# A change to a kernel

A Trainium2 kernel in raw Bass. Each change is traced through the code before it is run; then its result is given, and at the end why.

## The inputs

From the reference program:

~~~python
kernel_name = 'mk_seq_postln_d2_jaxref_r8_4cc7a8'
~~~

The reference program's inputs, by name, type and shape:

~~~text
L0_attn_hidden_states: float32 [1, 2048, 128]
L0_attn_qkv_w: float32 [384, 128]
L0_attn_q_norm_w: float32 [128]
L0_attn_k_norm_w: float32 [128]
L0_attn_lr_proj_w: float32 [12, 128]
L0_attn_lr_proj_b: float32 [12]
L0_attn_w0: float32 [4, 64, 32]
L0_attn_w1: float32 [4, 32, 64]
L0_attn_w2: float32 [4, 64, 32]
L0_ffn_router_w: float32 [8, 128]
L0_ffn_W1: float32 [8, 128, 512]
L0_ffn_b1: float32 [8, 512]
L0_ffn_W2: float32 [8, 512, 128]
L0_ffn_b2: float32 [8, 128]
L1_attn_Wq: float32 [128, 1024]
L1_attn_Wk: float32 [128, 1024]
L1_attn_Wv: float32 [128, 1024]
L1_attn_Wo: float32 [1024, 128]
L1_attn_bo: float32 [128]
L1_ffn_router_DE: float32 [128, 8]
L1_ffn_w1_eDF: float32 [8, 128, 352]
L1_ffn_w3_eDF: float32 [8, 128, 352]
L1_ffn_w2_eFD: float32 [8, 352, 128]
L1_ffn_ws1_DF: float32 [128, 352]
L1_ffn_ws3_DF: float32 [128, 352]
L1_ffn_ws2_FD: float32 [352, 128]
~~~

## The kernel

This version passes the check below. Parts that the changes do not touch are left out, as marked.

~~~python
from contextlib import ExitStack
import numpy as np
import concourse.bass as bass
import concourse.mybir as mybir
F32 = mybir.dt.float32
F32R = mybir.dt.float32r
BF16 = mybir.dt.bfloat16
I32 = mybir.dt.int32
U32 = mybir.dt.uint32
ALU = mybir.AluOpType
ACT = mybir.ActivationFunctionType
AX = mybir.AxisListType
P = 128
LN_EPS = 1e-5
TILE = 256
TP = TILE // P
CREDIT = 1000
class Tick:
    def __init__(self, counter, value, loop=None):
        self.counter, self.value, self.loop = counter, value, loop
# ... lines 21 to 26 left out
        self.book, self.name, self.n = book, name, n
# ... lines 28 to 38 left out
class Counter:
    def __init__(self, book, name, step, credit=CREDIT):
        self.book, self.name, self.step = book, name, step
# ... lines 42 to 46 left out
    def mark(self, instruction):
        instruction.then_inc(self.sem, self.step)
        self.count += self.step
        return Tick(self, self.count, self.book.loop)
class Queue:
    def __init__(self, book, name, engine):
        self.book, self.name, self.engine = book, name, engine
        self.counter = Counter(book, f"done_{name}", 1)
        self.seen = {}
    def wait(self, *ticks):
        for t in ticks:
            if t is None:
                continue
            loop, value = t.loop, t.value
            if loop is not None and not loop.open:
                value += (loop.n - 1) * loop.per(t.counter)
                loop = None
            key = (t.counter, loop)
            if self.seen.get(key, -1) >= value:
                continue
            self.seen[key] = value
            if loop is None:
                self.engine.wait_ge(t.counter.sem, value)
            else:
                self.engine.wait_ge(t.counter.sem, loop.index * loop.per(t.counter) + value)
    def done(self, instruction):
        return self.counter.mark(instruction)
class Book:
    def __init__(self, nc, ctx, known):
        self.nc, self.ctx, self.known, self.found = nc, ctx, known, {}
        self.counters, self.loop, self.events = [], None, {}
# ... lines 78 to 80 left out
    def dma(self, name, credit=CREDIT):
        return Counter(self, name, 16, credit)
    def run(self, name, n, body):
        loop = Loop(self, name, n)
        for q in self.queues:
            q.seen = {k: v for k, v in q.seen.items() if k[1] is None}
        with self.nc.Fori(0, n, 1) as i:
            loop.index, self.loop = i, loop
            self.events[name] = {}
            body(i)
        self.loop = None
        loop.close()
        for q in self.queues:
            q.seen = {k: v for k, v in q.seen.items() if k[1] is None}
def bcast(ap, shape):
    return ap.to_broadcast(list(shape))
class Net:
    def __init__(self, nc, ctx, known, io):
        self.nc, self.ctx, self.io = nc, ctx, io
        self.book = Book(nc, ctx, known)
        self.PE, self.A, self.V, self.G, self.S = self.book.queues
        self.psum = ctx.enter_context(nc.psum_tensor("psum", [P, 8, 512], F32))
        self.scratch = None
    def note(self, key, tick):
        book = self.book
        book.events[book.loop.name][key] = tick
        book.found[("event", book.loop.name, key)] = (tick.counter.name, tick.value - tick.loop.start[tick.counter])
    def prev(self, key):
        book, loop = self.book, self.book.loop
        if ("event", loop.name, key) not in book.known:
            return None
        name, offset = book.known[("event", loop.name, key)]
        counter = next(c for c in book.counters if c.name == name)
        return Tick(counter, loop.start[counter] + offset - loop.per(counter), loop)
# ... lines 115 to 118 left out
    def sb(self, name, shape, dt=F32, ctx=None):
        return (ctx or self.ctx).enter_context(self.nc.sbuf_tensor(name, shape, dt))
class Carry:
    def __init__(self, n, name):
        self.n, self.name, self.now = n, name, {}
    def get(self, key):
        if key in self.now:
            return self.now[key]
        if self.n.book.loop is not None:
            return self.n.prev(key)
        return self.n.book.events.get(self.name, {}).get(key)
# ... lines 130 to 134 left out
    def loop(self, count, body):
# ... lines 136 to 142 left out
def constants(n):
    nc, G = n.nc, n.G
    n.ident = n.sb("ident", [P, P])
# ... lines 146 to 148 left out
    n.before = n.sb("before", [P, P])
    n.eps = n.sb("eps", [P, 4])
# ... lines 151 to 154 left out
    G.wait(ts[-1])
    def keep(t, pattern, base, mult, op=ALU.is_ge, fill=0.0):
        k = G.done(nc.gpsimd.affine_select(out=t, in_=t, pattern=pattern, compare_op=op, fill=fill, base=base,
                                           channel_multiplier=mult))
        G.wait(k)
# ... lines 160 to 167 left out
    n.e_less = n.sb("e_less", [P, 8])
    n.steps = n.sb("steps", [P, 16])
    n.count = n.sb("count", [P, 24])
    for t, step, base in ((n.e_less, 1, -8), (n.steps, TILE, 0), (n.count, 1, 0)):
        i32 = n.sb(f"i32_{base}_{step}", [P, t.shape[1]], I32)
        k = G.done(nc.gpsimd.iota(i32[:, :], pattern=[[step, t.shape[1]]], base=base, channel_multiplier=0))
        G.wait(k)
        n.t_const = G.done(nc.gpsimd.tensor_copy(t[:, :], i32[:, :]))
HEADS, DH, HID, CHUNK = 4, 32, 64, 256
TPC = CHUNK // P
# ... lines 178 to 198 stand in the diff
        N0 = sb("N0", [P, 129])
        aI = sb("aI", [P, len(NS), P])
        wraw = sb("wraw", [P, 3, P])
        lraw = sb("lraw", [12, P])
        w02 = sb("w02", [HID, 2, HEADS, DH])
        nw = sb("nw", [P, 2, P])
        lb = sb("lb", [P, 12])
        d_w = n.book.dma("ttt_weights")
        for dst, src in (
            (wraw[:, :, :], io["L0_attn_qkv_w"].rearrange("(a p) d -> p a d", p=P)),
# ... lines 209 to 212 left out
            (nw[:, 0, :], io["L0_attn_q_norm_w"].rearrange("(a d) -> a d", a=1).to_broadcast([P, P])),
            (nw[:, 1, :], io["L0_attn_k_norm_w"].rearrange("(a d) -> a d", a=1).to_broadcast([P, P])),
# ... lines 215 to 226 left out
        t_wT = A.done(nc.scalar.activation(lwT[:, :], ps[:, 0, 384:396], ACT.Copy))
# ... lines 228 to 232 left out
        t_lb = V.done(nc.vector.tensor_scalar(lb[:, :], lb[:, :], BASE_LR_INV, None, ALU.add))
# ... lines 234 to 237 left out
        def row_norms(w, t_in, out, t_free):
            A.wait(t_in, t_free)
            t_sq = A.done(nc.scalar.activation(sqw[:, :, :], w[:, :, :], ACT.Square))
            PE.wait(t_sq, n.t_b3)
            t_s = PE.done(nc.tensor.matmul(ps[:, 3, 0:2 * HID], n.blocks[:, :], sqw[:, 0:2, :], start=True, stop=True))
            V.wait(t_sq)
            t_r = V.done(nc.vector.tensor_reduce(rs[:, 0:1], sqw[:, 2, :], AX.X, ALU.add))
            A.wait(t_s, t_r)
            t1 = A.done(nc.scalar.activation(out[:, 0:2 * HID], ps[:, 3, 0:2 * HID], ACT.Sqrt))
            return A.done(nc.scalar.activation(out[:, 128:129], rs[:, 0:1], ACT.Sqrt)), t1
        def blocks_of(t_w, t_free):
            V.wait(t_w, t_free)
            t_wb = V.done(nc.vector.tensor_tensor(
                WB[:, :, :, :], bcast(Wc[:, :, :].unsqueeze(2), [P, 3, HEADS, HID]),
                bcast(n.mask4[:, :, :].unsqueeze(1), [P, 3, HEADS, HID]), ALU.mult))
            PE.wait(t_wb)
            for g in range(2):
                t = PE.done(nc.tensor.transpose(ps[:, 7, g * P:(g + 1) * P],
                                                WB[:, 2, 2 * g:2 * g + 2, :].rearrange("p a b -> p (a b)"), n.ident[:, :]))
            A.wait(t, t_free)
            return t_wb, A.done(nc.scalar.activation(W1T[:, :, :].rearrange("p a b -> p (a b)"), ps[:, 7, 0:256], ACT.Copy))
        n.t_b3 = None
        V.wait(t_Wc)
# ... lines 261 to 413 stand in the diff
                                                 W1T[:, g, :], start=(g == 0), stop=(g == 1)))
            V.wait(k)
            yc = y_all[:, bass.ds(c * TPC, TPC), :]
            t_y = V.done(nc.vector.tensor_tensor(yc, ps[:, 2, 0:256].rearrange("p (a b) -> p a b", a=TPC),
                                                 x_all[:, bass.ds(c * TPC, TPC), :], ALU.add))
            V.wait(t_y)
# ... lines 420 to 455 stand in the diff
                    for t in range(TPC):
                        k = nc.tensor.matmul(ps[h * DH:(h + 1) * DH, 3, m * HID:(m + 1) * HID],
                                             lhs[:, t, h * DH:(h + 1) * DH], rhs[:, t * 256 + h * HID:t * 256 + (h + 1) * HID],
# ... lines 459 to 466 stand in the diff
            t = V.done(nc.vector.tensor_reduce(fn[:, :], sqw[:, :, :], AX.X, ALU.add))
            PE.wait(t)
            t = PE.done(nc.tensor.matmul(ps[:, 3, 256:259], n.blocks[:, :], fn[:, :], start=True, stop=True))
            A.wait(t)
            t = A.done(nc.scalar.activation(fn[:, :], ps[:, 3, 256:259], ACT.Sqrt))
            V.wait(t)
            t = V.done(nc.vector.tensor_scalar(fn[:, :], fn[:, :], 1e-7, None, ALU.add))
            V.wait(t)
            t = V.done(nc.vector.reciprocal(fn[:, :], fn[:, :]))
# ... lines 476 to 482 stand in the diff
            A.wait(k01)
            for m, rows in ((0, ps[0:HID, 4, 0:P]), (1, ps[HID:P, 4, 0:P]), (2, ps[0:HID, 6, 0:P])):
                if m == 2:
# ... lines 486 to 491 stand in the diff
                for m in range(3):
                    PE.wait(tXT[m])
                    tA[m] = PE.done(nc.tensor.matmul(ps[:, 4 + m, 0:P], XT[:, m, :], XT[:, m, :], start=True, stop=True))
                for m in range(3):
                    V.wait(tA[m])
                    tAb[m] = V.done(nc.vector.tensor_tensor(Ab[:, m, :], ps[:, 4 + m, 0:P], n.blocks[:, :], ALU.mult))
                for m in range(3):
                    PE.wait(tAb[m])
# ... lines 500 to 505 stand in the diff
                for m in range(3):
                    PE.wait(tG[m], tX[m])
                    k = nc.tensor.matmul(ps[:, 4 + m, 256:256 + HID], Gm[:, m, :], X[:, m, :], start=True, stop=True)
                    if not last:
                        k = nc.tensor.matmul(ps[0:HID, 4 + m, 384:512], X[:, m, :], Gm[:, m, :], start=True, stop=True)
                    k = PE.done(k)
                    if not last:
# ... lines 513 to 518 stand in the diff
            t_r, _ = row_norms(Wn, t_Wn, NR, None)
            V.wait(t_r, t_N0)
            t = V.done(nc.vector.tensor_scalar(NR[:, :], NR[:, :], 1e-5, None, ALU.add))
            V.wait(t)
            t = V.done(nc.vector.reciprocal(NR[:, :], NR[:, :]))
            V.wait(t)
            t = V.done(nc.vector.tensor_tensor(NR[:, :], NR[:, :], N0[:, :], ALU.mult))
# ... lines 526 to 541 stand in the diff
        t = n.V.done(n.nc.vector.bn_stats(stats[:, i, :], y_all[:, i, :]))
    return t
def layer_norm(n, y_all, stats, t_stats, out):
    nc, V, A = n.nc, n.V, n.A
    NT = y_all.shape[1]
    mv, sd = n.mv, n.sd
    V.wait(t_stats)
    for i in range(NT):
        t = V.done(nc.vector.bn_aggr(mv[:, i, :], stats[:, i, :]))
    A.wait(t)
    t = A.done(nc.scalar.activation(sd[:, :], mv[:, :, 1:2].rearrange("p a b -> p (a b)"), ACT.Sqrt, bias=n.eps[:, 1:2]))
    V.wait(t)
    t = V.done(nc.vector.reciprocal(sd[:, :], sd[:, :]))
# ... lines 555 to 559 left out
def transpose_all(n, x_all, xT, t_x, banks=(0, 1)):
    nc, PE, A = n.nc, n.PE, n.A
    PE.wait(t_x)
    free = [None] * len(banks)
    for g in range(x_all.shape[1] // 4):
        k = g % len(banks)
        PE.wait(free[k])
        for i in range(4):
            t = PE.done(nc.tensor.transpose(n.psum[:, banks[k], i * P:(i + 1) * P], x_all[:, 4 * g + i, :], n.ident[:, :]))
        A.wait(t)
        free[k] = A.done(nc.scalar.activation(xT[:, g * 512:(g + 1) * 512], n.psum[:, banks[k], :], ACT.Copy))
    return free[k]
def router(n, xT, rT, t_in, bank):
    nc, PE = n.nc, n.PE
    E = rT.shape[1]
    PE.wait(t_in)
    NT = xT.shape[1] // P
# ... lines 577 to 579 left out
def top_one(n, sb, logits, t_logits):
    nc, V, G = n.nc, n.V, n.G
    NT, E = logits.shape[1:]
# ... lines 583 to 598 left out
def capacity(n, sb, logits, mx, hot, t_mx, t_hot, cap):
    nc, V, A, PE = n.nc, n.V, n.A, n.PE
    NT, E = hot.shape[1:]
    ps = n.psum
# ... lines 603 to 620 left out
    t_hb = V.done(nc.vector.tensor_copy(hotb[:, :, :], hot[:, :, :]))
# ... lines 622 to 631 left out
    for i in range(NT):
# ... lines 633 to 643 left out
        PE.wait(t, t_hb)
# ... lines 645 to 661 left out
def dispatch(n, sb, hot, t_hot, tiles, bank, slots, experts):
    nc, V, PE = n.nc, n.V, n.PE
    NT, E = hot.shape[1:]
    ps = n.psum
# ... lines 666 to 681 left out
    src, d = 0, 1
    while d < NT:
# ... lines 684 to 687 left out
        src, d = 1 - src, 2 * d
# ... lines 689 to 717 left out
def scatter(n, rows, x_all, slots, t_in, name):
    n.G.wait(*t_in)
# ... lines 720 to 723 left out
def gather_add(n, rows, got, slots, t_in, name, base, y_all, stats):
    n.G.wait(*t_in)
    NT = got.shape[1]
# ... lines 727 to 736 left out
class Tiles:
    def __init__(self, n, sb, name, x_rows, y_rows, bank_in, bank_out):
        self.n, self.c = n, Carry(n, name)
        self.x_rows, self.y_rows = (r.rearrange("(t p) d -> p t d", p=P) for r in (x_rows, y_rows))
        self.xt, self.xT, self.yT, self.yt = (sb("tile_" + a, [P, 2, TILE]) for a in ("x", "xT", "yT", "y"))
        self.bank_in, self.bank_out = bank_in, bank_out
        self.d_x = [n.book.dma(f"{name}_x{u}") for u in range(2)]
        self.d_y = [n.book.dma(f"{name}_y{u}") for u in range(2)]
    def load(self, t, u):
        n, c = self.n, self.c
        n.S.wait(c.get(f"in{u}"))
# ... lines 748 to 757 left out
    def turn_out(self, t, u):
# ... lines 759 to 764 left out
        n.A.wait(k, c.get(f"st{u}"))
        k = n.A.done(n.nc.scalar.activation(self.yt[:, u, :], n.psum[:, self.bank_out, TILE:2 * TILE], ACT.Copy))
        c.put("out_free", k)
        n.S.wait(k)
        c.put(f"st{u}", self.d_y[u].mark(n.nc.sync.dma_start(
            self.y_rows[:, bass.ds(t * TP, TP), :], self.yt[:, u, :].rearrange("p (a d) -> p a d", a=TP))))
    def run(self, tiles, experts, prepare_up, prepare_down, up, down):
        def step(t, s, load=True, prep=True, out=True, dn=True):
            if prep:
                e = expert(t + 1)
                self.turn_in(1 - s)
                prepare_up(e, 1 - s)
            if load:
                self.load(t + 3, 1 - s)
            up(s)
            if out:
                self.turn_out(t - 2, s)
            if dn:
                down(1 - s)
            if prep:
                prepare_down(e, 1 - s)
        def expert(t):
            return self.n.nc.vector.value_load(experts[0:1, bass.ds(t, 1)], min_val=0, max_val=self.n.experts - 1)
        for u in range(2):
            self.load(u, u)
        self.turn_in(0)
        e = expert(0)
        prepare_up(e, 0)
        prepare_down(e, 0)
        self.load(2, 0)
        step(0, 0, out=False, dn=False)
        step(1, 1, out=False)
        pairs = (tiles - 6) // 2
        self.c.loop(pairs, lambda i: [step(2 * i + 2 + u, u) for u in range(2)])
        for t in range(2 * pairs + 2, tiles + 2):
            if t < tiles:
                step(t, t % 2, t + 3 < tiles, t + 1 < tiles)
            else:
                self.turn_out(t - 2, t % 2)
                if t == tiles:
                    down(1 - t % 2)
        return [self.c.get(f"st{u}") for u in range(2)]
def relu_experts(n, x_all, y_all, stats, t_x):
    nc, io, PE, A, V, G, S, ps = n.nc, n.io, n.PE, n.A, n.V, n.G, n.S, n.psum
    E, _, F = io["L0_ffn_W1"].shape
    FC = F // P
    NT = x_all.shape[1]
    cap = -(-NT * P * 5 // (4 * E))
    tiles = n.tiles
    with ExitStack() as mem:
        sb = lambda name, shape, dt=F32: n.sb("r_" + name, shape, dt, mem)
# ... lines 816 to 823 left out
        d_s, d_w = n.book.dma("relu_small"), n.book.dma("relu_weights")
        for dst, src in ((rraw[:, :], io["L0_ffn_router_w"]), (b1raw[:, :], io["L0_ffn_b1"]), (b2raw[:, :], io["L0_ffn_b2"])):
            t_s = d_s.mark(nc.sync.dma_start(dst, src))
        for dst, src in ((W1[:, :].rearrange("p (e f) -> p e f", e=E), io["L0_ffn_W1"].rearrange("e p f -> p e f")),
                         (W2[:, :].rearrange("p (g d) -> p g d", d=P), io["L0_ffn_W2"].rearrange("e (c p) d -> p (e c) d", p=P))):
# ... lines 829 to 854 left out
        get, put = tl.c.get, tl.c.put
        S.wait(t_sc)
# ... lines 857 to 866 left out
        def up(u):
            PE.wait(get(f"xT{u}"), get(f"W1{u}"), get(f"h{u}"))
# ... lines 869 to 886 left out
        t_st = tl.run(tiles, experts, prepare_up, prepare_down, up, down)
# ... lines 888 to 891 left out
def softmax_attention(n, x_all, y_all, stats, t_x):
    nc, io, PE, A, V, G, S, ps = n.nc, n.io, n.PE, n.A, n.V, n.G, n.S, n.psum
    NT = x_all.shape[1]
    T = NT * P
    D = 64
    QT = 512
    NU = T // QT
    pairs = io["L1_attn_Wq"].shape[1] // (2 * D)
    scale = 1.0 / float(np.sqrt(D))
# ... lines 901 to 903 left out
    with ExitStack() as mem:
        sb = lambda name, shape, dt=F32: n.sb("a_" + name, shape, dt, mem)
        xT = sb("xT", [P, T])
# ... lines 907 to 924 left out
        def get(key):
            if key in state:
                return state[key]
            if n.book.loop is not None:
                return n.prev(key)
            return n.book.events.get("heads", {}).get(key)
# ... lines 931 to 935 left out
        def load_qkv(pair, par):
            cols = slice(pair * P, (pair + 1) * P) if isinstance(pair, int) else bass.ds(pair * P, P)
            S.wait(get(f"Wq{par}"), get(f"Wk{par}"), get(f"Wv{par}"))
# ... lines 939 to 943 left out
        def load_o(pair, par):
            rows = slice(pair * P, (pair + 1) * P) if isinstance(pair, int) else bass.ds(pair * P, P)
            S.wait(get(f"Wo{par}"))
            put(f"do{par}", d_o[par].mark(nc.sync.dma_start(Wo[:, par, :], io["L1_attn_Wo"][rows, :])))
        def keys_job(par, qt, h, bank):
# ... lines 949 to 957 left out
            G.wait(k, get(f"K{par}"), get("pool_last"))
# ... lines 959 to 971 left out
        def queries_job(par, u, qt, h, bank):
# ... lines 973 to 981 left out
            G.wait(k, get("pool_last"))
# ... lines 983 to 1025 left out
        def weigh(step, par, u, kc):
# ... lines 1027 to 1042 left out
            for q, at, key, op in ((V, slice(POOL, 2 * QT), "addv", nc.vector.tensor_tensor),
                                   (G, slice(0, POOL), "addg", nc.gpsimd.tensor_tensor)):
                q.wait(get(f"exp{buf}"), get(f"{key}"), get(f"sums{u}") if kc == 1 else None)
# ... lines 1046 to 1060 left out
        def reciprocal_job(u, part, bank):
            at = slice(part * P, (part + 1) * P)
# ... lines 1063 to 1085 left out
        A.wait(t_b, t_x)
        t_y = A.done(nc.scalar.activation(y_all[:, :, :], bcast(bo[:, :].unsqueeze(2), [P, NT, P]), ACT.Copy))
        t_xT = transpose_all(n, x_all, xT, t_x, (0, 1, 2, 3))
        PE.wait(t_xT)
# ... lines 1090 to 1102 left out
        ready = dict(state)
# ... lines 1104 to 1106 left out
        def body(i, last):
            units = 2 * NU
            for g in range(units):
# ... lines 1110 to 1112 left out
                ga, gq = ((g + 1) // NU) % 2, (g + 1) % NU
# ... lines 1114 to 1160 left out
        S.wait(ready["dq0"])
# ... lines 1162 to 1171 left out
        for part in range(4):
# ... lines 1173 to 1175 left out
        for qt in range(NU):
# ... lines 1177 to 1179 left out
            at = slice(4 * qt, 4 * qt + 4)
# ... lines 1181 to 1187 left out
def gated_experts(n, x_all, y_all, stats, t_x):
    nc, io, PE, A, V, G, S, ps = n.nc, n.io, n.PE, n.A, n.V, n.G, n.S, n.psum
    E, _, F = io["L1_ffn_w1_eDF"].shape
    FC = -(-F // P)
    FP, FL = FC * P, F - (FC - 1) * P
    NT = x_all.shape[1]
    tiles = n.tiles
    QT = 512
    with ExitStack() as mem:
        sb = lambda name, shape, dt=F32: n.sb("g_" + name, shape, dt, mem)
# ... lines 1198 to 1206 left out
        for part in (w2v[lo:P, :, FC - 1, :], ws2[lo:P, FC - 1, :], ws13[:, :, F:FP], w13s[:, :, :, F:FP]):
            t_pad = V.done(nc.vector.memset(part, 0.0))
        d_w = [n.book.dma(f"gated_weights{i}") for i in range(3)]
        S.wait(t_pad)
        full = (FC - 1) * P
        t_w = [None] * 3
        for part, dst, src in (
            (0, rT[:, :], io["L1_ffn_router_DE"]),
            (1, ws13[:, 0, 0:F], io["L1_ffn_ws1_DF"]), (1, ws13[:, 1, 0:F], io["L1_ffn_ws3_DF"]),
            (1, ws2[:, 0:FC - 1, :], io["L1_ffn_ws2_FD"][0:full, :].rearrange("(c p) d -> p c d", p=P)),
            (1, ws2[0:FL, FC - 1, :], io["L1_ffn_ws2_FD"][full:F, :]),
            (2, w13[:, :, 0, :], io["L1_ffn_w1_eDF"].rearrange("e p f -> p e f")),
# ... lines 1219 to 1224 left out
        xT = sb("xT", [P, NT * P])
        xg = sb("xg", [P, NT, P])
        with ExitStack() as tmp:
            tb = lambda name, shape, dt=F32: n.sb("gr_" + name, shape, dt, tmp)
            gate = tb("gate", [P, NT])
            t_xT = transpose_all(n, x_all, xT, t_x)
# ... lines 1231 to 1235 left out
            G.wait(t)
# ... lines 1237 to 1240 left out
        sg = sb("sg", [P, FC, QT])
        hh = sb("hh", [P, FC, QT])
        def shared(i):
            PE.wait(n.prev("t"), n.prev("h"))
# ... lines 1245 to 1249 left out
            for c in range(FC):
                A.wait(ks[c], n.prev("h"))
# ... lines 1252 to 1255 left out
                V.wait(k, ks[FC + c], n.prev("down"))
                k = V.done(nc.vector.tensor_tensor(hh[:, c, :], ps[:, 3 + c, :], sg[:, c, :], ALU.mult))
            n.note("h", k)
            PE.wait(k, n.prev("y"))
# ... lines 1260 to 1265 left out
            at = bass.ds(i * 4, 4)
# ... lines 1267 to 1270 left out
        sig = sb("sig", [P, FC * TILE])
# ... lines 1272 to 1274 left out
        get, put = tl.c.get, tl.c.put
        S.wait(t_sc)
# ... lines 1277 to 1283 left out
        def up(u):
            PE.wait(get(f"xT{u}"), get(f"w13{u}"), get("gated"))
            hp = ps[:, 0:6, :].rearrange("p b t -> p (b t)")
            at = [3 * u * 512 + b * TILE for b in range(6)]
# ... lines 1288 to 1305 left out
        t_st = tl.run(tiles, experts, prepare_up, prepare_down, up, down)
# ... lines 1307 to 1309 left out
def program(nc, known, io, out, debug=None, start=0):
    with ExitStack() as ctx:
        n = Net(nc, ctx, known, io)
        NT = io["L0_attn_hidden_states"].shape[1] // P
# ... lines 1314 to 1317 left out
        x_all = n.sb("x_all", [P, NT, P])
        y_all = n.sb("y_all", [P, NT, P])
        stats = n.sb("stats", [P, NT, 6])
        n.mv = n.sb("mv", [P, NT, 2])
        n.sd = n.sb("sd", [P, NT])
        n.x_rows = [nc.dram_tensor(f"x_rows{i}", (n.tiles * TILE, P), F32, kind="Internal").ap() for i in range(2)]
        n.y_rows = [nc.dram_tensor(f"y_rows{i}", (n.tiles * TILE, P), F32, kind="Internal").ap() for i in range(2)]
        n.G.wait(n.t_const)
        zero = n.sb("zero", [P, P])
        t = n.G.done(nc.gpsimd.memset(zero[:, :], 0.0))
        d_z = n.book.dma("zero_rows")
        n.A.wait(t)
        for i in range(2):
            n.t_zero = d_z.mark(nc.scalar.dma_start(n.x_rows[i].rearrange("(t p) d -> p t d", p=P),
                                                    bcast(zero[:, :].unsqueeze(1), [P, n.tiles * TP, P])))
        d_in = n.book.dma("x_in")
        src = io["L0_attn_hidden_states"] if not start else debug["x"]
        t_in = d_in.mark(nc.sync.dma_start(x_all[:, :, :], src.rearrange("b (t p) d -> p (b t) d", p=P)))
        n.V.wait(t_in)
        d = n.book.dma("dbg")
        def dump(name, src, t):
            if debug and name in debug:
# ... lines 1340 to 1346 stand in the diff
        n.settle()
        if start < 2:
            t = relu_experts(n, x_all, y_all, stats, t_in)
            t_in = layer_norm(n, y_all, stats, t, x_all)
            dump("x2", x_all, t_in)
        if start < 3:
            t = softmax_attention(n, x_all, y_all, stats, t_in)
            t_in = layer_norm(n, y_all, stats, t, x_all)
            dump("x3", x_all, t_in)
        t = gated_experts(n, x_all, y_all, stats, t_in)
        t_in = layer_norm(n, y_all, stats, t, x_all)
        n.S.wait(t_in, n.t_zero)
        n.S.wait(d.mark(nc.sync.dma_start(out.rearrange("b (t p) d -> p (b t) d", p=P), x_all[:, :, :])))
        return n.book.found
_INS = ['L0_attn_hidden_states', 'L0_attn_qkv_w', 'L0_attn_q_norm_w', 'L0_attn_k_norm_w', 'L0_attn_lr_proj_w',
# ... lines 1362 to 1365 left out
def kernel(**inputs):
# ... lines 1367 to 1370 left out
    for _ in range(2):
        nc = _bacc.Bacc("TRN2", target_bir_lowering=False, num_devices=1)
        io = {name: nc.dram_tensor(f"in_{name}_dram", arrays[f"in_{name}_dram"].shape, F32, kind="ExternalInput").ap()
# ... lines 1374 to 1378 left out
~~~

## The check

Each version is built for the chip and then run in the instruction-level simulator with its race detector on. The run must end, and the outputs must be finite and agree with the reference within bounds. A version can fail by a data race, a semaphore race, a deadlock, NaN or inf, wrong values, a read of memory that it has not written, or a refusal by the build. The simulator fills memory that was never written with NaN and refuses most reads of bytes that still belong to an earlier tile.

## Change 1, to the kernel above

~~~diff
--- before.py
+++ after.py
@@ -178,21 +178,15 @@
 BASE_LR_INV = float(np.log(np.expm1(0.001)))
 NS = ((4.0848, -6.8946, 2.927), (3.9505, -6.3029, 2.6377), (3.7418, -5.5913, 2.3037),
       (2.8769, -3.1427, 1.2046), (2.8366, -3.0525, 1.2012))
-def ttt_attention(n, x_all, y_all, stats):
+def ttt_attention(n, x_all, y_all, stats, t_x):
     nc, io, PE, A, V, G, S, ps = n.nc, n.io, n.PE, n.A, n.V, n.G, n.S, n.psum
     NT = x_all.shape[1]
     NC = NT // TPC
     with ExitStack() as mem:
         sb = lambda name, shape, dt=F32: n.sb("t_" + name, shape, dt, mem)
-        qT = sb("qT", [P, NT * P])
-        kT = sb("kT", [P, NT * P])
-        vT = sb("vT", [P, NT * P])
-        kl0 = sb("kl0", [P, NT, P])
-        kl2 = sb("kl2", [P, NT, P])
-        vl1 = sb("vl1", [P, NT, P])
+        xT = sb("xT", [P, NT * P])
         wT = sb("wT", [P, 384])
         lwT = sb("lwT", [P, 12])
-        lr = sb("lr", [P, NT * 12])
         Wc = sb("Wc", [P, 3, HID])
         WB = sb("WB", [P, 3, HEADS, HID])
         W1T = sb("W1T", [P, 2, P])
@@ -261,153 +255,142 @@
         A.wait(t_w)
         t_N0, _ = row_norms(Wc, t_Wc, N0, None)
         t_WB, t_W1T = blocks_of(t_Wc, None)
-        xs = sb("xs", [P, TPC, P])
-        xT = sb("xT", [P, TPC * P])
+        t_xT = transpose_all(n, x_all, xT, t_x, (4, 5, 6))
+        PE.wait(t_xT, t_wT)
+        for i in range(NT):
+            k = PE.done(nc.tensor.matmul(ps[:, 2, i * 12:(i + 1) * 12], xT[:, i * P:(i + 1) * P], lwT[:, :], start=True, stop=True))
+        z, s_, w_, w2_, ac, lr = (sb(a, [P, NT * 12]) for a in ("z", "s_", "w_", "w2_", "ac", "lr"))
+        V.wait(k, t_lb)
+        t_z = V.done(nc.vector.tensor_tensor(z[:, :].rearrange("p (a b) -> p a b", a=NT),
+                                             ps[:, 2, 0:NT * 12].rearrange("p (a b) -> p a b", a=NT),
+                                             bcast(lb[:, :].unsqueeze(1), [P, NT, 12]), ALU.add))
+        V.wait(t_z)
+        t = V.done(nc.vector.scalar_tensor_tensor(s_[:, :], z[:, :], -1.0, z[:, :], ALU.mult, ALU.min))
+        A.wait(t)
+        t = A.done(nc.scalar.activation(s_[:, :], s_[:, :], ACT.Sigmoid))
+        V.wait(t)
+        t = V.done(nc.vector.tensor_scalar(w_[:, :], s_[:, :], -1.0, 2.0, ALU.mult, ALU.add))
+        V.wait(t)
+        t = V.done(nc.vector.reciprocal(w_[:, :], w_[:, :]))
+        V.wait(t)
+        t = V.done(nc.vector.tensor_tensor(w_[:, :], w_[:, :], s_[:, :], ALU.mult))
+        V.wait(t)
+        t = V.done(nc.vector.tensor_tensor(w2_[:, :], w_[:, :], w_[:, :], ALU.mult))
+        V.wait(t)
+        t = V.done(nc.vector.tensor_scalar(ac[:, :], w2_[:, :], 1.0 / 17, None, ALU.mult))
+        for k in (15, 13, 11, 9, 7, 5, 3):
+            V.wait(t)
+            t = V.done(nc.vector.scalar_tensor_tensor(ac[:, :], ac[:, :], 1.0 / k, w2_[:, :], ALU.add, ALU.mult))
+        V.wait(t)
+        t = V.done(nc.vector.scalar_tensor_tensor(ac[:, :], ac[:, :], 1.0, w_[:, :], ALU.add, ALU.mult))
+        V.wait(t)
+        t = V.done(nc.vector.tensor_scalar(ac[:, :], ac[:, :], 2.0, None, ALU.mult))
+        V.wait(t)
+        t_lr = V.done(nc.vector.scalar_tensor_tensor(lr[:, :], z[:, :], 0.0, ac[:, :], ALU.max, ALU.add))
+        xTs = sb("xTs", [P, CHUNK])
         sq = sb("sq", [P, TPC, 256])
         qw = sb("qw", [P, TPC, 256])
         vv = sb("vv", [P, TPC, P])
         ss = sb("ss", [P, 4])
         s2 = sb("s2", [P, 16])
-        z = sb("z", [P, 24])
-        s_ = sb("s_", [P, 24])
-        w_ = sb("w_", [P, 24])
-        w2_ = sb("w2_", [P, 24])
-        ac = sb("ac", [P, 24])
-        d_x = n.book.dma("ttt_x")
-        x_rows = io["L0_attn_hidden_states"].rearrange("b (t p) d -> p (b t) d", p=P)
-        def project(c):
-            S.wait(n.prev("x"))
-            t_x = d_x.mark(nc.sync.dma_start(xs[:, :, :], x_rows[:, bass.ds(c * TPC, TPC), :]))
-            PE.wait(t_x, n.prev("xT"))
-            for t in range(TPC):
-                k = PE.done(nc.tensor.transpose(ps[:, 0, t * P:(t + 1) * P], xs[:, t, :], n.ident[:, :]))
-            n.note("x", k)
-            A.wait(k, n.prev("xT_sb"))
-            k = A.done(nc.scalar.activation(xT[:, :], ps[:, 0, 0:256], ACT.Copy))
-            n.note("xT", k)
-            PE.wait(k, n.prev("qk"), n.prev("v"), n.prev("lr"), t_wT)
-            for t in range(TPC):
-                lhs = xT[:, t * P:(t + 1) * P]
-                nc.tensor.matmul(ps[:, 1, t * 256:(t + 1) * 256], lhs, wT[:, 0:256], start=True, stop=True)
-                nc.tensor.matmul(ps[:, 2, t * P:(t + 1) * P], lhs, wT[:, 256:384], start=True, stop=True)
-                k = PE.done(nc.tensor.matmul(ps[:, 3, t * 12:(t + 1) * 12], lhs, lwT[:, :], start=True, stop=True))
-            n.note("xT_sb", k)
-            qk = ps[:, 1, :]
-            A.wait(k, n.prev("sq2"))
-            t_sq = A.done(nc.scalar.activation(sq[:, :, :].rearrange("p a b -> p (a b)"), qk, ACT.Square))
-            V.wait(t_sq, n.prev("qkv_t"), n.prev("lrs"))
-            t_qw = V.done(nc.vector.tensor_tensor(qw[:, :, :].rearrange("p a (m d) -> p a m d", m=2),
-                                                  qk.rearrange("p (a m d) -> p a m d", a=TPC, m=2),
-                                                  bcast(nw[:, :, :].unsqueeze(1), [P, TPC, 2, P]), ALU.mult))
-            n.note("qk", t_qw)
-            t_ss = V.done(nc.vector.tensor_reduce(ss[:, :], sq[:, :, :].rearrange("p a (m d) -> p (a m) d", m=2),
-                                                  AX.X, ALU.add))
-            A.wait(t_qw, t_ss)
-            t_sq2 = A.done(nc.scalar.activation(sq[:, :, :], qw[:, :, :], ACT.Square))
-            V.wait(t_sq2)
-            t_s2 = V.done(nc.vector.tensor_reduce(s2[:, :], sq[:, :, :].rearrange("p a (h d) -> p (a h) d", d=DH),
-                                                  AX.X, ALU.add))
-            n.note("sq2", t_s2)
-            A.wait(t_s2)
-            A.done(nc.scalar.activation(ss[:, :], ss[:, :], ACT.Sqrt, bias=n.eps[:, 0:1], scale=1.0 / P))
-            t_n2 = A.done(nc.scalar.activation(s2[:, :], s2[:, :], ACT.Sqrt))
-            V.wait(t_n2)
-            t = V.done(nc.vector.reciprocal(ss[:, :], ss[:, :]))
-            V.wait(t)
-            rb = bcast(ss[:, :].unsqueeze(2), [P, 4, 4])
-            s2v = s2[:, :].rearrange("p (g h) -> p g h", h=4)
-            t = V.done(nc.vector.tensor_tensor(s2v, s2v, rb, ALU.mult))
-            V.wait(t)
-            t = V.done(nc.vector.tensor_scalar(s2[:, :], s2[:, :], 1e-5, None, ALU.add))
-            V.wait(t)
-            t = V.done(nc.vector.reciprocal(s2[:, :], s2[:, :]))
-            V.wait(t)
-            t = V.done(nc.vector.tensor_tensor(s2v, s2v, rb, ALU.mult))
-            V.wait(t)
-            qwh = qw[:, :, :].rearrange("p a (h d) -> p (a h) d", d=DH)
-            t_qk = V.done(nc.vector.tensor_tensor(qwh, qwh, bcast(s2[:, :].unsqueeze(2), [P, 16, DH]), ALU.mult))
-            t_z = V.done(nc.vector.tensor_tensor(z[:, :].rearrange("p (a b) -> p a b", a=TPC),
-                                                 ps[:, 3, 0:24].rearrange("p (a b) -> p a b", a=TPC),
-                                                 bcast(lb[:, :].unsqueeze(1), [P, TPC, 12]), ALU.add))
-            n.note("lr", t_z)
-            V.wait(t_z)
-            t = V.done(nc.vector.scalar_tensor_tensor(s_[:, :], z[:, :], -1.0, z[:, :], ALU.mult, ALU.min))
-            A.wait(t)
-            t = A.done(nc.scalar.activation(s_[:, :], s_[:, :], ACT.Sigmoid))
-            V.wait(t)
-            t = V.done(nc.vector.tensor_scalar(w_[:, :], s_[:, :], -1.0, 2.0, ALU.mult, ALU.add))
-            V.wait(t)
-            t = V.done(nc.vector.reciprocal(w_[:, :], w_[:, :]))
-            V.wait(t)
-            t = V.done(nc.vector.tensor_tensor(w_[:, :], w_[:, :], s_[:, :], ALU.mult))
-            V.wait(t)
-            t = V.done(nc.vector.tensor_tensor(w2_[:, :], w_[:, :], w_[:, :], ALU.mult))
-            V.wait(t)
-            t = V.done(nc.vector.tensor_scalar(ac[:, :], w2_[:, :], 1.0 / 17, None, ALU.mult))
-            for k in (15, 13, 11, 9, 7, 5, 3):
+        qTs, kTs, vTs = (sb(a, [P, CHUNK]) for a in ("qTs", "kTs", "vTs"))
+        k0s, k2s, v1s = (sb(f"{a}s", [P, TPC, P]) for a in ("k0", "k2", "v1"))
+        def project(c, ev, prev, t_bank, t_used):
+            def turn():
+                G.wait(prev("used_xT"), t_xT)
+                ev["xTs"] = G.done(nc.gpsimd.tensor_copy(xTs[:, :], xT[:, bass.ds(c * CHUNK, CHUNK)]))
+            def products():
+                PE.wait(ev["xTs"], t_wT, *t_bank())
+                for t in range(TPC):
+                    lhs = xTs[:, t * P:(t + 1) * P]
+                    k1 = PE.done(nc.tensor.matmul(ps[:, 1, t * 256:(t + 1) * 256], lhs, wT[:, 0:256], start=True, stop=True))
+                    k2 = PE.done(nc.tensor.matmul(ps[:, 2, t * P:(t + 1) * P], lhs, wT[:, 256:384], start=True, stop=True))
+                ev["used_xT"] = k2
+                A.wait(k1, prev("s2"))
+                ev["sq"] = A.done(nc.scalar.activation(sq[:, :, :].rearrange("p a b -> p (a b)"), ps[:, 1, :], ACT.Square))
+                A.wait(k2, prev("turned"), prev("scaled"))
+                ev["vv"] = A.done(nc.scalar.activation(vv[:, :, :].rearrange("p a b -> p (a b)"), ps[:, 2, 0:256], ACT.Copy))
+                V.wait(ev["sq"], prev("turned"), prev("scaled"))
+                ev["qw"] = V.done(nc.vector.tensor_tensor(qw[:, :, :].rearrange("p a (m d) -> p a m d", m=2),
+                                                          ps[:, 1, :].rearrange("p (a m d) -> p a m d", a=TPC, m=2),
+                                                          bcast(nw[:, :, :].unsqueeze(1), [P, TPC, 2, P]), ALU.mult))
+            def squares():
+                ev["ss"] = V.done(nc.vector.tensor_reduce(ss[:, :], sq[:, :, :].rearrange("p a (m d) -> p (a m) d", m=2), AX.X, ALU.add))
+                A.wait(ev["qw"], ev["ss"])
+                ev["sq2"] = A.done(nc.scalar.activation(sq[:, :, :], qw[:, :, :], ACT.Square))
+            def roots():
+                V.wait(ev["sq2"])
+                ev["s2"] = V.done(nc.vector.tensor_reduce(s2[:, :], sq[:, :, :].rearrange("p a (h d) -> p (a h) d", d=DH), AX.X, ALU.add))
+                A.wait(ev["s2"])
+                A.done(nc.scalar.activation(ss[:, :], ss[:, :], ACT.Sqrt, bias=n.eps[:, 0:1], scale=1.0 / P))
+                ev["n2"] = A.done(nc.scalar.activation(s2[:, :], s2[:, :], ACT.Sqrt))
+            def scales():
+                V.wait(ev["n2"])
+                t = V.done(nc.vector.reciprocal(ss[:, :], ss[:, :]))
                 V.wait(t)
-                t = V.done(nc.vector.scalar_tensor_tensor(ac[:, :], ac[:, :], 1.0 / k, w2_[:, :], ALU.add, ALU.mult))
-            V.wait(t)
-            t = V.done(nc.vector.scalar_tensor_tensor(ac[:, :], ac[:, :], 1.0, w_[:, :], ALU.add, ALU.mult))
-            V.wait(t)
-            t = V.done(nc.vector.tensor_scalar(ac[:, :], ac[:, :], 2.0, None, ALU.mult))
-            V.wait(t, n.prev("lrs"))
-            lrc = ac[:, :]
-            t_lr = V.done(nc.vector.scalar_tensor_tensor(w_[:, :], z[:, :], 0.0, lrc, ALU.max, ALU.add))
-            A.wait(n.prev("qkv_t"), n.prev("lrs"))
-            t_v = A.done(nc.scalar.activation(vv[:, :, :].rearrange("p a b -> p (a b)"), ps[:, 2, 0:256], ACT.Copy))
-            n.note("v", t_v)
-            l4 = w_[:, :].rearrange("p (a h j) -> p a h j", a=TPC, j=3)
-            G.wait(t_lr, t_qk, t_v)
-            for j, src, dst in ((0, qw[:, :, P:256], kl0), (2, qw[:, :, P:256], kl2), (1, vv[:, :, :], vl1)):
-                t_g = G.done(nc.gpsimd.tensor_tensor(
-                    dst[:, bass.ds(c * TPC, TPC), :].rearrange("p a (h d) -> p a h d", d=DH),
-                    src.rearrange("p a (h d) -> p a h d", d=DH),
-                    bcast(l4[:, :, :, j:j + 1], [P, TPC, HEADS, DH]), ALU.mult))
-            n.note("lrs", t_g)
-            PE.wait(t_qk, t_v, n.prev("tr"))
-            for m in range(3):
-                for t in range(TPC):
-                    src = vv[:, t, :] if m == 2 else qw[:, t, m * P:(m + 1) * P]
-                    at = (m * TPC + t) * P
-                    k = PE.done(nc.tensor.transpose(ps[:, 4 + at // 512, at % 512:at % 512 + P], src, n.ident[:, :]))
-            n.note("qkv_t", k)
-            A.wait(k)
-            A.done(nc.scalar.activation(qT[:, bass.ds(c * CHUNK, CHUNK)], ps[:, 4, 0:256], ACT.Copy))
-            A.done(nc.scalar.activation(kT[:, bass.ds(c * CHUNK, CHUNK)], ps[:, 4, 256:512], ACT.Copy))
-            n.note("tr", A.done(nc.scalar.activation(vT[:, bass.ds(c * CHUNK, CHUNK)], ps[:, 5, 0:256], ACT.Copy)))
-        V.wait(t_lb)
-        n.book.run("project", NC, project)
-        kTs, vTs = sb("kTs", [P, CHUNK]), sb("vTs", [P, CHUNK])
-        k0s, k2s, v1s = (sb(f"{a}s", [P, TPC, P]) for a in ("k0", "k2", "v1"))
-        sig, hb, sg, hd, dg, dh, v1, u = (sb(a, [P, 512]) for a in ("sig", "hb", "sg", "hd", "dg", "dh", "v1", "u"))
-        sigq, tq, hq = (sb(a, [P, 512]) for a in ("sigq", "tq", "hq"))
+                rb = bcast(ss[:, :].unsqueeze(2), [P, 4, 4])
+                s2v = s2[:, :].rearrange("p (g h) -> p g h", h=4)
+                t = V.done(nc.vector.tensor_tensor(s2v, s2v, rb, ALU.mult))
+                V.wait(t)
+                t = V.done(nc.vector.tensor_scalar(s2[:, :], s2[:, :], 1e-5, None, ALU.add))
+                V.wait(t)
+                t = V.done(nc.vector.reciprocal(s2[:, :], s2[:, :]))
+                V.wait(t)
+                t = V.done(nc.vector.tensor_tensor(s2v, s2v, rb, ALU.mult))
+                G.wait(t)
+                qwh = qw[:, :, :].rearrange("p a (h d) -> p (a h) d", d=DH)
+                ev["qk"] = G.done(nc.gpsimd.tensor_tensor(qwh, qwh, bcast(s2[:, :].unsqueeze(2), [P, 16, DH]), ALU.mult))
+            def rates():
+                l4 = lr[:, bass.ds(c * (TPC * 12), TPC * 12)].rearrange("p (a h j) -> p a h j", a=TPC, j=3)
+                G.wait(t_lr, ev["qk"], ev["vv"], *t_used())
+                for j, src, dst in ((0, qw[:, :, P:256], k0s), (2, qw[:, :, P:256], k2s), (1, vv[:, :, :], v1s)):
+                    t_g = G.done(nc.gpsimd.tensor_tensor(
+                        dst[:, :, :].rearrange("p a (h d) -> p a h d", d=DH), src.rearrange("p a (h d) -> p a h d", d=DH),
+                        bcast(l4[:, :, :, j:j + 1], [P, TPC, HEADS, DH]), ALU.mult))
+                ev["scaled"] = t_g
+            def transposes():
+                PE.wait(ev["qk"], ev["vv"], *t_bank())
+                for m in range(3):
+                    for t in range(TPC):
+                        src = vv[:, t, :] if m == 2 else qw[:, t, m * P:(m + 1) * P]
+                        bank, at = ((0, 0), (0, 256), (2, 256))[m]
+                        k = PE.done(nc.tensor.transpose(ps[:, bank, at + t * P:at + (t + 1) * P], src, n.ident[:, :]))
+                ev["turned"] = k
+            def features():
+                A.wait(ev["turned"], *t_used())
+                A.done(nc.scalar.activation(qTs[:, :], ps[:, 0, 0:256], ACT.Copy))
+                A.done(nc.scalar.activation(kTs[:, :], ps[:, 0, 256:512], ACT.Copy))
+                ev["ready"] = A.done(nc.scalar.activation(vTs[:, :], ps[:, 2, 256:512], ACT.Copy))
+            return turn, products, squares, roots, scales, rates, transposes, features
+        sig, gb, hb, db, sg, hd, dg, dh, v1, u = (sb(a, [P, 512]) for a in ("sig", "gb", "hb", "db", "sg", "hd", "dg", "dh", "v1", "u"))
+        sigq, gq, uq, hq = (sb(a, [P, 512]) for a in ("sigq", "gq", "uq", "hq"))
         X = sb("X", [P, 3, HID])
         XT = sb("XT", [P, 3, P])
         Ab, T1, Gm = (sb(a, [P, 3, P]) for a in ("Ab", "T1", "Gm"))
         fn = sb("fn", [P, 3])
-        d_s = n.book.dma("ttt_stage")
-        t_xt0 = V.done(nc.vector.memset(XT[:, :, :], 0.0))
-        def stage(c):
-            for dst, src in ((kTs[:, :], kT[:, bass.ds(c * CHUNK, CHUNK)]), (vTs[:, :], vT[:, bass.ds(c * CHUNK, CHUNK)]),
-                             (k0s[:, :, :], kl0[:, bass.ds(c * TPC, TPC), :]), (k2s[:, :, :], kl2[:, bass.ds(c * TPC, TPC), :]),
-                             (v1s[:, :, :], vl1[:, bass.ds(c * TPC, TPC), :])):
-                t = d_s.mark(nc.sync.dma_start(dst, src))
-            return t
-        def forward(c, b, t_free0, t_free1, t_free2):
-            PE.wait(t_free0, t_free1, b["WB"])
+        V.done(nc.vector.memset(XT[:, :, :], 0.0))
+        last_scan = {}
+        def prev(key):
+            return n.prev(key) if n.book.loop is not None else n.book.events.get("scan", {}).get(key)
+        def forward_products(t_ready):
+            PE.wait(prev("WB"), t_ready, prev("X5"))
             for m in range(2):
                 for g in range(2):
-                    t = PE.done(nc.tensor.matmul(ps[:, m, g * 256:(g + 1) * 256],
+                    t = PE.done(nc.tensor.matmul(ps[:, 5 + m, g * 256:(g + 1) * 256],
                                                  WB[:, m, 2 * g:2 * g + 2, :].rearrange("p a b -> p (a b)"),
-                                                 qT[:, bass.ds(c * CHUNK, CHUNK)], start=True, stop=True))
-            A.wait(t, b["sigq"])
-            t_sq = A.done(nc.scalar.activation(sigq[:, :], ps[:, 0, :], ACT.Sigmoid))
-            V.wait(t_sq, b["tq"])
-            t_t = V.done(nc.vector.tensor_tensor(tq[:, :], ps[:, 0, :], sigq[:, :], ALU.mult))
-            V.wait(t_t, b["hq"])
-            t_h = V.done(nc.vector.tensor_tensor(hq[:, :], ps[:, 1, :], tq[:, :], ALU.mult))
-            PE.wait(t_h, t_free2, b["W1T"])
+                                                 qTs[:, :], start=True, stop=True))
+            A.wait(t, prev("hq"))
+            A.done(nc.scalar.activation(sigq[:, :], ps[:, 5, :], ACT.Sigmoid))
+            A.done(nc.scalar.activation(gq[:, :], ps[:, 5, :], ACT.Copy))
+            t_q = A.done(nc.scalar.activation(uq[:, :], ps[:, 6, :], ACT.Copy))
+            return t, t_q
+        def gate_job(t_q):
+            G.wait(t_q, prev("o"))
+            t = G.done(nc.gpsimd.tensor_tensor(gq[:, :], gq[:, :], sigq[:, :], ALU.mult))
+            G.wait(t)
+            return G.done(nc.gpsimd.tensor_tensor(hq[:, :], uq[:, :], gq[:, :], ALU.mult))
+        def forward_output(c, t_h, t_bank):
+            PE.wait(t_h, t_bank, prev("W1T"))
             for t in range(TPC):
                 for g in range(2):
                     k = PE.done(nc.tensor.matmul(ps[:, 2, t * P:(t + 1) * P], hq[:, g * 256 + t * P:g * 256 + (t + 1) * P],
@@ -420,36 +403,38 @@
             for t in range(TPC):
                 t_st = V.done(nc.vector.bn_stats(stats[:, bass.ds(c * TPC + t, 1), :].rearrange("p a s -> p (a s)"),
                                                  y_all[:, bass.ds(c * TPC + t, 1), :].rearrange("p a d -> p (a d)")))
-            return t_h, k, t_st
+            return k, t_y, t_st
         def update(c):
-            PE.wait(n.prev("stage"), n.prev("hq"), n.prev("y"), n.prev("WB"))
+            ev = {}
+            PE.wait(prev("ready"), prev("y"), prev("WB"))
+            tk = [None] * 3
             for m, lhs in ((0, kTs), (1, kTs), (2, vTs)):
                 for t in range(TPC):
                     k = nc.tensor.matmul(ps[:, m, t * 256:(t + 1) * 256], lhs[:, t * P:(t + 1) * P],
                                          WB[:, m].rearrange("p h i -> p (h i)"), start=True, stop=True)
-                tk = PE.done(k)
-                if m == 0:
-                    A.wait(tk)
-                    t_sig = A.done(nc.scalar.activation(sig[:, :], ps[:, 0, :], ACT.Sigmoid))
-                if m == 1:
-                    A.wait(tk)
-                    t_hb = A.done(nc.scalar.activation(hb[:, :], ps[:, 1, :], ACT.Copy))
+                tk[m] = PE.done(k)
+            A.wait(tk[0])
+            t_sig = A.done(nc.scalar.activation(sig[:, :], ps[:, 0, :], ACT.Sigmoid))
+            A.wait(tk[1])
+            t_hb = A.done(nc.scalar.activation(hb[:, :], ps[:, 1, :], ACT.Copy))
+            A.wait(tk[2])
+            t_db = A.done(nc.scalar.activation(db[:, :], ps[:, 2, :], ACT.Copy))
             V.wait(t_sig)
             t_sg = V.done(nc.vector.tensor_tensor(sg[:, :], ps[:, 0, :], sig[:, :], ALU.mult))
-            G.wait(t_sg, t_hb)
-            t_hid = G.done(nc.gpsimd.tensor_tensor(hd[:, :], sg[:, :], hb[:, :], ALU.mult))
             V.wait(t_sg)
             t_v1 = V.done(nc.vector.scalar_tensor_tensor(v1[:, :], sg[:, :], -1.0, sig[:, :], ALU.add, ALU.mult))
-            V.wait(tk, t_hb)
-            t_dh = V.done(nc.vector.tensor_tensor(dh[:, :], ps[:, 2, :], sg[:, :], ALU.mult))
-            t_dg = V.done(nc.vector.tensor_tensor(dg[:, :], ps[:, 2, :], hb[:, :], ALU.mult))
+            V.wait(t_hb, t_db)
+            t_dg = V.done(nc.vector.tensor_tensor(dg[:, :], db[:, :], hb[:, :], ALU.mult))
             V.wait(t_v1)
             t_u = V.done(nc.vector.tensor_tensor(u[:, :], sg[:, :], v1[:, :], ALU.subtract))
             V.wait(t_u)
             t_dga = V.done(nc.vector.tensor_tensor(dg[:, :], dg[:, :], u[:, :], ALU.mult))
-            fb = {"WB": None, "W1T": n.prev("W1T"), "sigq": n.prev("hq"), "tq": n.prev("hq"), "hq": n.prev("y")}
-            t_h, t_o, t_st = forward(c, fb, t_sg, t_hb, t_dg)
-            PE.wait(n.prev("X5"))
+            G.wait(t_sg, t_hb, t_db)
+            t_dh = G.done(nc.gpsimd.tensor_tensor(dh[:, :], db[:, :], sg[:, :], ALU.mult))
+            t_hid = G.done(nc.gpsimd.tensor_tensor(hd[:, :], sg[:, :], hb[:, :], ALU.mult))
+            t_q, t_qa = forward_products(None)
+            t_h = gate_job(t_qa)
+            PE.wait(prev("X5"))
             for m, lhs, rhs, tr in ((1, k2s, dh, t_dh), (2, v1s, hd, t_hid), (0, k0s, dg, t_dga)):
                 PE.wait(tr)
                 for h in range(HEADS):
@@ -459,8 +444,9 @@
                                              start=(t == 0), stop=(t == 1), tile_position=(0, h * DH))
             t_gr = PE.done(k)
             grads = ps[:, 3, 0:192].rearrange("p (m i) -> p m i", m=3)
-            S.wait(t_gr)
-            n.note("stage", stage(c + 1))
+            out = {}
+            parts = list(project(c + 1, ev, prev, lambda: (t_sg, t_hb, t_db, out["y"]), lambda: (t_gr, t_q)))
+            parts.pop(0)()
             A.wait(t_gr)
             t = A.done(nc.scalar.activation(sqw[:, :, :], grads, ACT.Square))
             V.wait(t)
@@ -476,7 +462,7 @@
             V.wait(t)
             t_X = V.done(nc.vector.tensor_tensor(X[:, :, :], grads, bcast(fn[:, :].unsqueeze(2), [P, 3, HID]), ALU.mult))
             n.t_b3 = t_X
-            PE.wait(t_X)
+            PE.wait(t_X, t_qa)
             tX, tXT = [t_X] * 3, [None] * 3
             k01 = PE.done(nc.tensor.transpose(ps[:, 4, 0:P], X[:, 0:2, :].rearrange("p a b -> p (a b)"), n.ident[:, :]))
             k2 = PE.done(nc.tensor.transpose(ps[0:HID, 6, 0:P], X[:, 2, :], n.ident[:, :]))
@@ -486,6 +472,8 @@
                     A.wait(k2)
                 tXT[m] = A.done(nc.scalar.activation(XT[0:HID, m, :], rows, ACT.Copy))
             tXT[0] = tXT[1]
+            k_o, t_y, t_st = forward_output(c, t_h, t_db)
+            out["y"] = t_y
             for it, (_, cb, cc) in enumerate(NS):
                 last = it == len(NS) - 1
                 tA, tAb, tT, tAA, tG = ([None] * 3 for _ in range(5))
@@ -500,6 +488,8 @@
                     tAA[m] = PE.done(nc.tensor.matmul(ps[:, 4 + m, P:2 * P], Ab[:, m, :], Ab[:, m, :], start=True, stop=True))
                     V.wait(tAb[m])
                     tT[m] = V.done(nc.vector.scalar_tensor_tensor(T1[:, m, :], Ab[:, m, :], cb, aI[:, it, :], ALU.mult, ALU.add))
+                if parts:
+                    parts.pop(0)()
                 for m in range(3):
                     V.wait(tAA[m], tT[m])
                     tG[m] = V.done(nc.vector.scalar_tensor_tensor(Gm[:, m, :], ps[:, 4 + m, P:2 * P], cc, T1[:, m, :], ALU.mult, ALU.add))
@@ -513,6 +503,8 @@
                         A.wait(k)
                         tX[m] = A.done(nc.scalar.activation(X[:, m, :], ps[:, 4 + m, 256:256 + HID], ACT.Copy))
                         tXT[m] = A.done(nc.scalar.activation(XT[0:HID, m, :], ps[0:HID, 4 + m, 384:512], ACT.Copy))
+                if it >= 3:
+                    parts.pop(0)()
             V.wait(k)
             t_Wn = V.done(nc.vector.tensor_tensor(Wn[:, :, :], ps[:, 4:7, 256:256 + HID], Wc[:, :, :], ALU.add))
             n.note("X5", t_Wn)
@@ -526,16 +518,19 @@
             V.wait(t)
             V.done(nc.vector.tensor_tensor(Wc[:, 0:2, :], Wn[:, 0:2, :], NR[:, 0:128].rearrange("p (a b) -> p a b", a=2), ALU.mult))
             t = V.done(nc.vector.tensor_scalar(Wc[:, 2, :], Wn[:, 2, :], NR[:, 128:129], None, ALU.mult))
-            t_wb, t_w1t = blocks_of(t, t_o)
-            for key, tick in (("WB", t_wb), ("W1T", t_w1t), ("hq", t_h), ("y", t_st)):
+            t_wb, t_w1t = blocks_of(t, k_o)
+            assert not parts
+            ev.update(WB=t_wb, W1T=t_w1t, hq=t_h, y=t_y, o=k_o, st=t_st)
+            for key, tick in ev.items():
                 n.note(key, tick)
+        ev = {}
+        for part in project(0, ev, lambda key: None, lambda: (t_z,), lambda: ()):
+            part()
         n.settle()
-        t_s0 = stage(0)
-        PE.wait(t_s0)
         n.book.run("scan", NC - 1, update)
-        last = n.book.events["scan"]
-        return forward(NC - 1, {"WB": last["WB"], "W1T": last["W1T"], "sigq": last["hq"], "tq": last["hq"], "hq": last["y"]},
-                       last["y"], last["stage"], last["hq"])[2]
+        t_q, t_qa = forward_products(prev("ready"))
+        t_h = gate_job(t_qa)
+        return forward_output(NC - 1, t_h, prev("y"))[2]
 def row_stats(n, y_all, stats, t, eng_wait=True):
     n.V.wait(t)
     for i in range(y_all.shape[1]):
@@ -1340,7 +1335,7 @@
                 n.S.wait(t)
                 n.S.wait(d.mark(nc.sync.dma_start(debug[name].rearrange("(t p) d -> p t d", p=P), src[:, :, :])))
         if start < 1:
-            t = ttt_attention(n, x_all, y_all, stats)
+            t = ttt_attention(n, x_all, y_all, stats, t_in)
             dump("y1", y_all, t)
             t_in = layer_norm(n, y_all, stats, t, x_all)
             dump("x1", x_all, t_in)
~~~

### Trace

1. Hunks in order.
- Signature: gains `t_x`. Tensors `qT,kT,vT,kl0,kl2,vl1` go; `xT` becomes [P, NT*P].
- Setup: `transpose_all` on banks 4-6, all learning rates at once in bank 2, and `project` split into eight closures. New staging tiles `xTs,qTs,kTs,vTs,k0s,k2s,v1s`; DMA counters `ttt_x` and `ttt_stage` go.
- `forward` becomes `forward_products` (banks 5, 6), `gate_job` (G) and `forward_output` (bank 2).
- `update`: bank 2 is copied to `db`; `dh` and `hd` run on G.
- Closures are popped between iterations; events are noted from `ev`; a prologue `project(0, ...)` and a new epilogue are added. The caller passes `t_in`.

2. Setup. `transpose_all` waits `t_x`, cycles banks 4, 5, 6 and returns the last ACT tick. ACT is strict FIFO, and its counter rises once per marked instruction, so that tick covers every copy. `PE.wait(t_xT, t_wT)` precedes the rate matmuls. Do the columns fit? Each tile takes 12 fp32, so the bank holds NT up to 42. The old version kept six NT·512 B tiles plus `x_all` and `y_all` in about 208 KiB, so NT is below 52; an NT of 32 gives 384 columns. No group accumulates, so repeated `start=True` in the bank is harmless. `V.wait(k, t_lb)` closes the read, and each later step in the chain waits on its predecessor. The arithmetic matches the removed lines, only wider.

3. Space: at NT=32, 96 KiB goes. Added are 16 KiB for `xT`, about 9 KiB for six rate tiles, and about 16 KiB of new 512-wide and staging tiles. The total shrinks. `gb` is allocated and never touched.

4. Closure count: eight are returned. `turn` is popped after the gradients; five pops come before `Gm`, and two more at `it >= 3`. 1+5+2=8, so `assert not parts` holds. Order: it0 products, it1 squares, it2 roots, it3 scales and rates, it4 transposes and features. `out["y"]` is set before it0, so the lambda finds it.

5. Prologue, c=0. `t_bank` is `(t_z,)`: bank 2 was read by V for `z`. Bank 0 held the weight transposes, read by A up to `t_wT`, which PE waits on. Every `prev` is None, and nothing earlier used those tiles. `n.settle()` follows, so trip 0's previous-trip waits (values at or below the loop start) have their work done. The body of `settle` is left out; its call before loops stands as before.

6. Banks 0-2 in a trip. Start: `PE.wait(prev("ready"), prev("y"), prev("WB"))`. Among last trip's readers: bank 0 by A in `features`, before `ready`; bank 1 by A (`sq`) and V (`qw`); bank 2 by A (`vv`, `vTs`) and V (`t_y`). V's `qw` read leads to `sq2`, `s2`, `n2`, `qk`, `turned`, `ready`, so it is covered. Can A and V meet in bank 0? `V.wait(t_sig)` orders `sg` after the sigmoid. In bank 1, `V.wait(ev["sq"])` puts V after A. The old V reads of bank 2 now use `db`.

7. Bank 2 again. `forward_output` waits `t_db`, then V's `t_y` waits the last `k`. Products wait `out["y"]` before writing columns 0:256. A reads after `k2`, while PE may go on with banks 4-6. Transposes to columns 256:512 wait `ev["vv"]`. No two engines overlap there.

8. Banks 5, 6. `forward_products` waits `prev("X5")`, V's read of banks 4-6. A copies them out, ending at `t_qa`; `PE.wait(t_X, t_qa)` precedes the transpose into bank 6 and the Newton-Schulz writes to 5. Ordered.

9. `qTs` and the staged tiles: could `features` overwrite `qTs` too early? It waits `t_used()`, which is `(t_gr, t_q)`, and `t_q` is the last matmul reading `qTs`. `kTs` and `vTs` are read before `t_gr` on PE, whose matmuls complete in program order. `rates` waits the same ticks before writing `k0s,k2s,v1s`.

10. Does next trip's gradient matmul see those G writes? No line waits `scaled` on PE. It does wait `t_dh` and `t_hid`, later ticks of the G counter, and every earlier G instruction increments that counter once. The Pool engine warns only that a following Pool instruction is not held back; a semaphore total including the three products does cover them. Trip 0 has `settle`.

11. G reading its own output: `gq` is rewritten, then `G.wait(t)` precedes `hq`; `rates` waits `ev["qk"]`. All are partition-local and in SBUF, legal for G. `hq` is rewritten after `prev("o")`, and `gq,sigq,uq` after `prev("hq")`.

12. `s2` is now read by G. Next trip's V reduction into `s2`: V has already waited `prev("scaled")` before `qw`, and `scaled` follows `qk`, which read `s2`. `qw` and `vv` wait `prev("turned")` and `prev("scaled")`. `sq` waits `prev("s2")`. `xTs` waits `prev("used_xT")`. Each rewrite has its wait.

13. `dh, hd, dg` against last trip's gradient matmuls: G waits `t_sg`, which follows `tk[0]`, a PE instruction later than those matmuls; V waits `t_hb` after `tk[1]`. `t_dga` waits `t_u`, later than `t_dg` on V. `WB` and `W1T` are rewritten after `k_o`, which follows `t_q` on PE. Bank 7 is refilled after PE waited `prev("W1T")`.

14. Deadlock? PE products need `xTs` (G, behind the gate, which needs `t_qa`) and `y` (V, needing earlier PE `k_o`). V's `qw` needs A `sq`, needing PE `k1`, issued before. In it1, A's `sq2` needs V `ss`, queued ahead of V's `Gm`. In it3 V needs `n2` issued in it2; in it4 PE needs `qk` issued in it3. Every dependence points backwards in program order.

15. Last trip c=NC-2 projects NC-1, in range. The epilogue takes closed-loop ticks for `ready`, `WB`, `X5`, `hq`, `o`, `y`, `W1T`, which resolve to the final trip. Bank 2 is free after `ready`. `[2]` returns `t_st`. All `ev` ticks are made inside the loop, so `note` finds `tick.loop`. The `XT` memset has no stored tick, but `settle` comes before A writes `XT`.

16. Weighing. No unordered access, cycle or unwritten read was found. The riskiest new access is PE's read of `k0s,k2s,v1s`, closed by `PE.wait(tr)` on later G ticks; the next is `qTs`, closed by `t_q`. The forecast is a pass, with residual doubt over left-out setup lines and NT.

Verdict before the run: it passes the check (chance of passing: 86 in 100).

### Result

The version passed the check.

## Why change 1 passed

A near version failed with a data race:

~~~text
PsumBankConflict: PSUM bank conflict (core 0): DVE READ(psum) and the earlier PE WRITE(psum) both use PSUM bank 2, partitions 0-31, and nothing orders them: the earlier instruction is PE instruction #45 and engine DVE is only synchronized with PE instructions through #41.
Prior Instruction I-232 :  PE Matmult out=[dt.float32@psum_set+1152:[[4096, 128], [1, 128]]] in=[dt.float32@t_wT_set+256:[[384, 128], [1, 128]], dt.float32@t_xTs_set+128:[[256, 128], [1, 128]]] start_tensor_calc=True stop_tensor_calc=True tile_size=(128, 128) tile_position=(0, 0)  update:S[done_pe]++1
[cut]
~~~

From that version to this one:

~~~diff
--- before.py
+++ after.py
@@ -525,5 +525,5 @@
                 n.note(key, tick)
         ev = {}
-        for part in project(0, ev, lambda key: None, lambda: (), lambda: ()):
+        for part in project(0, ev, lambda key: None, lambda: (t_z,), lambda: ()):
             part()
         n.settle()
~~~

The easiest place to break was PSUM bank 2 before the scan. The rate matmuls fill `ps[:, 2, i * 12:(i + 1) * 12]`, DVE reads them for `t_z`, and the prologue's `products` then writes `ps[:, 2, t * P:(t + 1) * P]` from PE.

`PE.wait(ev["xTs"], t_wT, *t_bank())` holds PE back only for what it is handed. `xTs` depends on `t_xT`, not on the rates. With `lambda: ()` nothing made PE wait for DVE's read. `lambda: (t_z,)` adds that wait.

The near run shows it. Its PE write lies at `psum_set+1152`, which is 2·512 + 128: bank 2, columns 128 to 255, the `t = 1` product with `t_wT_set+256`. `products` issues four matmuls, so #45 as the last of them makes #41 the last rate matmul, the one `V.wait(k, t_lb)` waits for. The cut message does not name the DVE read, which is likely `t_z`.

The Trainium skill's PSUM page states the rule: two different engines on one bank and 32-partition quadrant at the same time collide, whatever the columns. Inside the scan the same hook carries `(t_sg, t_hb, t_db, out["y"])`, so each trip waits for the bank's earlier readers. Chip behaviour: not run.

The trace in hindsight. The forecast was right. Step 5 decided it: `(t_z,)` because "bank 2 was read by V for `z`", the dependence the near run lacked. Step 16 ranked `k0s,k2s,v1s` riskiest instead.

Step 1: "New staging tiles `xTs,qTs,kTs,vTs,k0s,k2s,v1s`": only `xTs` and `qTs` are new; the removed lines already allocated the other five.

Step 3: "about 9 KiB for six rate tiles" counts `lr`, which already existed; five at NT=32 take 7.5 KiB. "about 16 KiB of new 512-wide and staging tiles": `gb,db,gq,uq` (8 KiB) plus `xTs,qTs` (2 KiB) make 10 KiB. The total still shrinks.

Its NT of 32 was a guess: 2·NT PE instructions up to #41 allow at most 20. Step 5 on bank 0 and steps 5, 10 and 15 on `settle` rested on left-out lines.

To carry over. When a PSUM bank is reused between a one-off setup stage and a hoisted first trip of a loop body, check that a wait in the first trip's own wait list, or one before it such as a `settle`, covers the last read of the bank, since no previous-trip event covers it.
